# A change to a kernel

A Trainium2 kernel in raw Bass. Each change is traced through the code before it is run; then its result is given, and at the end why.

## The inputs

From the reference program:

~~~python
kernel_name = 'mk_sandwich_d1_jaxref_r8_9ef7e9'
~~~

The reference program's inputs, by name, type and shape:

~~~text
L0_attn_x: float32 [16, 512, 128]
L0_attn_w_qkv: float32 [384, 128]
L0_attn_b_qkv: float32 [384]
L0_attn_w_g1: float32 [8, 128]
L0_attn_b_g1: float32 [8]
L0_attn_w_g2: float32 [128, 8]
L0_attn_b_g2: float32 [128]
L0_attn_w_out: float32 [128, 128]
L0_attn_b_out: float32 [128]
L0_attn_ln_g: float32 [128]
L0_attn_ln_b: float32 [128]
L0_ffn_router_w: float32 [8, 128]
L0_ffn_rg: float32 [8, 128, 512]
L0_ffn_ru: float32 [8, 128, 512]
L0_ffn_rd: float32 [8, 512, 128]
L0_ffn_sg: float32 [128, 1024]
L0_ffn_su: float32 [128, 1024]
L0_ffn_sd: float32 [1024, 128]
~~~

## The kernel

This version passes the check below. Parts that the changes do not touch are left out, as marked.

~~~python
from contextlib import ExitStack
import concourse.bass as bass
from concourse import mybir
ALU = mybir.AluOpType
ACT = mybir.ActivationFunctionType
AX = mybir.AxisListType
F32 = mybir.dt.float32
F32R = mybir.dt.float32r
BF16 = mybir.dt.bfloat16
U32 = mybir.dt.uint32
ts = bass.ts
ds = bass.ds
P = 128
H = 128
LN_EPS = 1e-5
RMS_EPS = 1.1920929e-07
HEAD_DIM = 8
def build(nc, x, w_qkv_t, b_qkv, b_qkv_t, w_g1, b_g1, w_g2_t, b_g2, w_out_t, b_out, ln_g, ln_b,
          router_t, rg, ru, rd, sg, su, sd, out):
    B, N, _ = x.shape
    J = N // P
    E = rg.shape[0]
    IR = rg.shape[2]
    IS = sg.shape[1]
    CR = IR // P
    CS = IS // P
    CAP = max(int(1.25 * B * N / E), 1)
    SLOTS = E * CAP
    BLOCKS = [(a, min(N, CAP - a)) for a in range(0, CAP, N)]
    NBLK = len(BLOCKS)
    K = 2
    LAG = 3
    RING = 4
    slot_x = nc.dram_tensor("slot_x", [SLOTS, H], F32, kind="Internal").ap()
    slot_y = nc.dram_tensor("slot_y", [SLOTS + 1, H], F32, kind="Internal").ap()
    with ExitStack() as ctx:
        def sb(name, shape, dt=F32):
            return ctx.enter_context(nc.sbuf_tensor(name, shape, dt))
        def sem(name):
            return ctx.enter_context(nc.semaphore(name))
        bank = [ctx.enter_context(nc.psum_tensor(f"bank{i}", [P, 512], F32)) for i in range(8)]
        passed = sem("passed")
        def alone(eng):
            eng.sem_inc(passed, 1)
        def need(eng, s, count):
            if not isinstance(count, int) or count > 0:
                eng.wait_ge(s, count)
# ... lines 48 to 59 left out
        def expert_loads(e):
            return [(raw[:, 0:IR], rg[ds(e, 1)].rearrange("e p i -> p (e i)")),
                    (raw[:, IR:2 * IR], ru[ds(e, 1)].rearrange("e p i -> p (e i)")),
                    (raw[:, 2 * IR:3 * IR].rearrange("p (c h) -> p c h", h=H),
                     rd[ds(e, 1)].rearrange("e (c p) h -> p (e c) h", p=P))]
        rd_sum = sb("rd_sum", [P, IR // P])
        w_summed, w_centred = sem("w_summed"), sem("w_centred")
        def centre_rd(v, e):
            w = raw[:, 2 * IR:3 * IR].rearrange("p (c h) -> p c h", h=H)
            v.wait_ge(w_in, e * 48 + 48)
            v.reduce_sum(rd_sum[:, :], w, AX.X).then_inc(w_summed, 1)
            v.wait_ge(w_summed, e + 1)
            v.scalar_tensor_tensor(out=w, in0=rd_sum[:, :].rearrange("p (c o) -> p c o", o=1)
                                   .broadcast_to([P, CR, H]), scalar=-1.0 / H, in1=w,
                                   op0=ALU.mult, op1=ALU.add).then_inc(w_centred, 1)
        with ExitStack() as c1:
            def sb1(name, shape, dt=F32):
                return c1.enter_context(nc.sbuf_tensor("a_" + name, shape, dt))
# ... lines 78 to 97 left out
            ones_row = sb1("ones_row", [1, P])
            ones_r = sb1("ones_r", [1, P], F32R)
            wr = sb1("wr", [P, E])
            wr_hi = sb1("wr_hi", [P, E], F32R)
            wr_lo = sb1("wr_lo", [P, E], F32R)
            head_mask = sb1("head_mask", [P, H])
            identb = sb1("identb", [P, P], BF16)
            before = sb1("before", [P, P], BF16)
            onesb = sb1("onesb", [P, P], BF16)
            expert_id = sb1("expert_id", [P, J * E])
            expert_base = sb1("expert_base", [P, J * E])
            st = sb1("st", [P, J * 6])
            mv = sb1("mv", [P, J * 2])
            ve = sb1("ve", [P, 2 * J])
            rs = sb1("rs", [P, 2 * J])
            ve_o = sb1("ve_o", [P, J])
            rs_o = sb1("rs_o", [P, J])
            xn = sb1("xn", [P, N])
            xn_t = sb1("xn_t", [P, N])
            q_t = sb1("q_t", [P, N])
            ek_t = sb1("ek_t", [P, N])
            ek = sb1("ek", [P, N])
            tg = [sb1(f"tg{q}", [P, N]) for q in range(2)]
            kmax = sb1("kmax", [P, 1])
            kbias = sb1("kbias", [P, 1])
# ... lines 123 to 178 left out
            S = {n: sem(n) for n in names}
# ... lines 180 to 182 left out
            SCATTERS = 16 * K * J
            SHARED_1 = B // 2
            FILLS = SLOTS * H // P // 1024 + 1
# ... lines 186 to 190 left out
            def over_features(t):
                return t.rearrange("p (j o) -> p j o", o=1).broadcast_to([P, J, H])
            def steps(fori, step):
                for i in range(4):
                    step(i // 2, i, i % 2)
                with fori(2, B // 2 - 1) as h:
                    step(h, h * 2, 0)
                    step(h, h * 2 + 1, 1)
                for i in range(B - 2, B + 2):
                    step(i // 2, i, i % 2)
            def stages(i):
                if not isinstance(i, int):
                    return (True,) * 7
                return i < B, 1 <= i <= B, i >= 2, i >= 2, i + 1 < B, i + 2 < B, i >= 3
# ... lines 205 to 216 left out
                def load_x(i, q):
                    sp.dma_start(res[:, ds(i * N, N)],
                                 x[ds(i, 1)].rearrange("b (p j) h -> p (b j h)", p=P)).then_inc(x_in[q], 16)
# ... lines 220 to 227 left out
                def next_x(i, q):
                    sp.wait_ge(S["mv1"], i - 1)
                    load_x(i, q)
# ... lines 231 to 243 left out
            def _(g):
# ... lines 245 to 267 left out
                def power(dst, src, ready, done, n, width):
                    g.wait_ge(S[ready], n + 1)
                    g.tensor_tensor(dst[:, 0:width], src[:, 0:width], mhalf[:, 0:width], ALU.pow).then_inc(S[done], 1)
                def low(m, c):
                    g.wait_ge(S["hhi"], m * CS + c + 1)
                    need(g, S["down"], m * CS + c - RING + 1)
                    g.tensor_tensor(h_lo[c % RING][:, :], hid[c % 2], h_hi[c % RING][:, :].bitcast(F32),
                                    ALU.subtract).then_inc(S["hlo_odd"], 1)
                def scatter(q, cs):
                    for c in cs:
                        g.indirect_dma_start(
                            out=slot_x, out_offset=bass.IndirectOffsetOnAxis(ap=slot_now[q][:, c:c + 1], axis=0),
                            in_=tile_of(xf[q], c % J), in_offset=None,
                            bounds_check=SLOTS - 1, oob_is_err=False).then_inc(scattered[q], 16)
                def step(h, i, q):
                    attend, project, route, share, ahead, moments, routed = stages(i)
                    if isinstance(i, int) and i == 3:
                        g.wait_ge(S["filled"], 16 * FILLS)
                    if routed:
                        g.wait_ge(S["slot_now"], i - 2)
                        alone(g)
                        scatter(1 - q, range(0, 2))
                    if routed and not (isinstance(i, int) and i > B):
                        low(h - 1 - (1 - q), 4 * (1 - q) + 3)
                    if routed:
                        scatter(1 - q, range(2, 5))
                    if project:
                        power(rs3, ve3, "ve3", "rs3", i - 1, J)
                    if routed:
                        scatter(1 - q, range(5, 8))
                    if share and not (isinstance(i, int) and i >= B):
                        low(h - 1, 4 * q + 1)
                    if project:
                        power(rs4, ve4, "ve4", "rs4", i - 1, J)
                    if attend:
                        power(rs_o, ve_o, "ve_o", "rs_o", i, J)
                    power(rs, ve, "ve12", "rs12", i + 2, 2 * J)
                g.wait_ge(S["ident"], 7)
                for b in range(2):
                    power(rs, ve, "ve12", "rs12", b, 2 * J)
                steps(g.Fori, step)
                g.wait_ge(S["slot_now"], B)
                scatter((B - 1) % 2, range(K * J))
                for q in range(2):
                    g.wait_ge(scattered[q], SCATTERS * B // 2)
            @block.scalar
            def _(act):
                def copy(dst, src):
                    return nc.scalar.activation(dst, src, ACT.Copy)
                def squares_of(ready, n, ssq, done, scratch):
                    act.wait_ge(S[ready], n + 1)
                    for j in range(J):
                        o = nc.scalar.activation(tile_of(scratch, j), tile_of(oy_ps, j), ACT.Square,
                                                 accum_out=ssq[:, j:j + 1])
                    o.then_inc(S[done], 1)
                def silu(m, c):
                    act.wait_ge(S["gate"], m * CS + c + 1)
                    need(act, S["hid"], m * CS + c)
                    nc.scalar.activation(gated, gate_ps[:, :], ACT.Silu).then_inc(S["silu"], 1)
                def high(m, c):
                    act.wait_ge(S["hid"], m * CS + c + 1)
                    need(act, S["down"], m * CS + c - RING + 1)
                    copy(h_hi[c % RING][:, :], hid[c % 2]).then_inc(S["hhi"], 1)
                def shared_out(m):
                    act.wait_ge(S["down"], m * CS + CS)
                    need(act, S["yr_ps"], m)
                    copy(y_t[:, :], sy_ps[:, :]).then_inc(S["yt"], 1)
                def shared_rows(m):
                    act.wait_ge(S["yr_ps"], m + 1)
                    copy(shared[:, ds(m * N, N)], small_ps[:, :]).then_inc(S["yr"], 1)
                def weight_tanh(r):
                    act.wait_ge(S["dls"], r + 1)
                    nc.scalar.activation(tw[:, :], dls[:, :], ACT.Tanh, scale=0.5).then_inc(S["tanh_w"], 1)
                def high_shared(k):
                    copy(s_hi[:, k * IS:(k + 1) * IS], s_raw[:, k * IS:(k + 1) * IS]).then_inc(S["s_hi_done"], 1)
                def turn_xn(b):
                    act.wait_ge(S["xnT_ps"], b + 1)
                    need(act, S["g_in"], b)
                    copy(xn_t[:, :], turn_ps[:, :]).then_inc(S["xnT"], 1)
                def step(h, i, q):
                    attend, project, route, share, ahead, moments, routed = stages(i)
                    n, r, m, c = i - 1, i - 2, h - 1, 4 * q
                    later = not (isinstance(m, int) and m == 0)
                    if attend:
                        act.wait_ge(S["kbias"], i + 1)
                        nc.scalar.activation(ek_t[:, :], kg_ps[:, :], ACT.Exp, bias=kbias[:, 0:1], scale=1.0,
                                             accum_out=ksum[:, 0:1]).then_inc(S["exp"], 1)
                    if routed:
                        high(m if q == 1 else m - 1, 3 if q == 1 else CS - 1)
                    if project:
                        act.wait_ge(S["onT_ps"], n + 1)
                        nc.scalar.activation(oa, turn_ps[:, :], ACT.Identity, bias=lnb[:, 0:1],
                                             scale=lng[:, 0:1]).then_inc(S["oa"], 1)
                    if attend:
                        act.wait_ge(S["ekT_ps"], i + 1)
                        copy(ek[:, :], small_ps[:, :]).then_inc(S["ek"], 1)
                    if routed:
                        weight_tanh(r - 1)
                    if attend:
                        act.wait_ge(S["g_in"], i + 1)
                        nc.scalar.activation(tg[q][:, :], kg_ps[:, :], ACT.Tanh, bias=bg_half[:, 0:1],
                                             scale=0.5).then_inc(S["tanh_g"], 1)
                    if isinstance(i, int) and i == 0:
                        for k in range(2):
                            act.wait_ge(s_in[k], 16)
                            high_shared(k)
                    if share:
                        silu(m, c)
                    if project:
                        squares_of("y_ps", n, ssq_y, "ssq_y", ek_t)
                    if route:
                        act.wait_ge(S["lgt_ps"], r + 1)
                        copy(lgt[:, :], kg_ps[0:E, :]).then_inc(S["lgt"], 1)
# ... lines 381 to 384 left out
                    if share:
                        high(m, c)
                        silu(m, c + 1)
                    if ahead:
# ... lines 389 to 421 left out
            def _(v):
# ... lines 423 to 426 left out
                v.memset(takenb[:, :], 0.0).then_inc(S["setup_dve"], 1)
                v.memset(ve[:, :], 1.0).then_inc(S["setup_dve"], 1)
                def res_tile(b, j):
                    return res[:, ds(b * N + j * H, H)]
                def centre_sd():
                    w = s_raw[:, 2 * IS:3 * IS].rearrange("p (c h) -> p c h", h=H)
                    v.wait_ge(s_in[2], 16)
                    v.reduce_sum(sd_sum[:, :], w, AX.X).then_inc(S["sd_sums"], 1)
                    v.wait_ge(S["sd_sums"], 1)
                    v.scalar_tensor_tensor(out=w, in0=sd_sum[:, :].rearrange("p (c o) -> p c o", o=1)
                                           .broadcast_to([P, CS, H]), scalar=-1.0 / H, in1=w,
                                           op0=ALU.mult, op1=ALU.add).then_inc(S["sd_centred"], 1)
                def low_shared(k):
                    v.wait_ge(S["s_hi_done"], k + 1)
                    v.tensor_tensor(s_lo[:, k * IS:(k + 1) * IS], s_raw[:, k * IS:(k + 1) * IS],
                                    s_hi[:, k * IS:(k + 1) * IS].bitcast(F32), ALU.subtract).then_inc(S["s_lo_done"], 1)
                    v.wait_ge(S["s_lo_done"], k + 1)
                def hidden(m, c):
                    v.wait_ge(S["silu"], m * CS + c + 1)
                    v.wait_ge(S["up"], m * CS + c + 1)
                    need(v, S["hlo_odd" if c % 2 else "hlo_even"], m * (CS // 2) + c // 2)
                    v.tensor_tensor(hid[c % 2], gated, up_ps[:, :], ALU.mult).then_inc(S["hid"], 1)
                def low(m, c):
                    v.wait_ge(S["hhi"], m * CS + c + 1)
                    need(v, S["down"], m * CS + c - RING + 1)
                    v.tensor_tensor(h_lo[c % RING][:, :], hid[c % 2], h_hi[c % RING][:, :].bitcast(F32),
                                    ALU.subtract).then_inc(S["hlo_odd" if c % 2 else "hlo_even"], 1)
                def stats_of_x(b, q, loads):
                    v.wait_ge(x_in[q], loads * 16)
                    alone(v)
                    for j in range(J):
                        o = v.bn_stats(st[:, 6 * j:6 * j + 6], res_tile(b, j))
                    o.then_inc(S["stats1"], 1)
                def moments_of_x(b):
                    v.wait_ge(S["stats1"], b + 1)
                    need(v, S["xn"], b)
                    alone(v)
                    for j in range(J):
                        o = v.bn_aggr(mv[:, 2 * j:2 * j + 2], st[:, 6 * j:6 * j + 6])
                    o.then_inc(S["mv1"], 1)
                    v.wait_ge(S["mv1"], b + 1)
                    return v.tensor_scalar(ve[:, 0:J], var_of(mv), LN_EPS, None, ALU.add)
                def normalise_x(b):
                    v.wait_ge(S["rs12"], b + 1)
                    need(v, S["aT_ps"], b)
                    for j in range(J):
                        o = v.tensor_scalar(tile_of(xn, j), res_tile(b, j), mean_of(mv, j), rs[:, j:j + 1],
                                            ALU.subtract, ALU.mult)
                    o.then_inc(S["xn"], 1)
                def weights_of(r):
                    v.wait_ge(S["tanh_w"], r + 1)
                    v.tensor_scalar(wts[:, ds(r * K * J, J)], tw[:, :], 0.5, 0.5, ALU.mult, ALU.add)
                    v.tensor_scalar(wts[:, ds(r * K * J + J, J)], tw[:, :], -0.5, 0.5, ALU.mult,
                                    ALU.add).then_inc(S["wts"], 1)
                def logit_distance(r):
                    v.wait_ge(S["dl"], r + 1)
                    v.wait_ge(S["rs12"], r + 5)
                    v.tensor_tensor(dls[:, :], dl[:, :], rs[:, J:2 * J], ALU.mult).then_inc(S["dls"], 1)
                def sum_slots(r):
                    v.wait_ge(S["picked"], r + 1)
                    v.tensor_reduce(slotf[:, :], picked[:, :].rearrange("p (c e) -> p c e", e=E), AX.X,
                                    ALU.add).then_inc(S["slotf"], 1)
                def write_slots(r, q):
                    v.wait_ge(S["slotf"], r + 1)
                    v.tensor_scalar(slot_now[q][:, :], slotf[:, :], float(SLOTS), None,
                                    ALU.add).then_inc(S["slot_now"], 1)
                    v.tensor_scalar(slots[:, ds(r * K * J, K * J)], slotf[:, :], float(SLOTS), None,
                                    ALU.add).then_inc(S["slots"], 1)
                def step(h, i, q):
                    attend, project, route, share, ahead, moments, routed = stages(i)
                    n, r, m, c = i - 1, i - 2, h - 1, 4 * q
                    if attend:
                        v.wait_ge(S["k_in"], i + 1)
                        v.tensor_reduce(kmax[:, :], kg_ps[:, :], AX.X, ALU.max, negate=True).then_inc(S["kmax"], 1)
                    if attend:
                        v.wait_ge(S["kmax"], i + 1)
                        v.tensor_scalar(kbias[:, :], kmax[:, :], bqkv[:, 1:2], bqkv[:, 1:2], ALU.subtract,
                                        ALU.add).then_inc(S["kbias"], 1)
                    if routed:
                        logit_distance(r - 1)
                        low(m if q == 1 else m - 1, 2 if q == 1 else CS // 2 + 2)
                    if isinstance(i, int) and i > B:
                        low(m, 3)
                    if project:
                        v.wait_ge(S["oa"], n + 1)
                        v.wait_ge(S["tanh_g"], n + 1)
                        v.scalar_tensor_tensor(out=u, in0=tg[1 - q][:, :], scalar=1.0, in1=oa,
                                               op0=ALU.add, op1=ALU.mult).then_inc(S["u"], 1)
                    if attend:
                        v.wait_ge(S["exp"], i + 1)
                        v.reciprocal(rksum[:, :], ksum[:, :]).then_inc(S["rksum"], 1)
                    if routed:
                        weights_of(r - 1)
                    if attend:
                        v.wait_ge(S["aT_ps"], i + 1)
                        v.tensor_copy(a_t[:, :], small_ps[:, 0:H]).then_inc(S["aT"], 1)
                    if isinstance(i, int) and i == 2:
                        v.wait_ge(S["filled"], 16 * FILLS)
                    if share:
                        hidden(m, c)
                    if attend:
                        v.wait_ge(S["kv_ps"], i + 1)
                        v.scalar_tensor_tensor(out=kv[:, :], in0=small_ps[:, 0:H], scalar=rksum[:, 0:1],
                                               in1=bv_row[:, :], op0=ALU.mult, op1=ALU.add).then_inc(S["kvn"], 1)
                        v.wait_ge(S["kvn"], i + 1)
                        v.tensor_tensor_reduce(out=kvh[:, :], in0=kv[:, :], in1=head_mask[:, :], scale=1.0,
                                               scalar=0.0, op0=ALU.mult, op1=ALU.add,
                                               accum_out=kv_sum[:, 0:1]).then_inc(S["kvh"], 1)
                    if project:
                        v.wait_ge(S["ssq_y"], n + 1)
                        v.tensor_scalar(ve3[:, :], ssq_y[:, :], 1.0 / H, LN_EPS, ALU.mult,
                                        ALU.add).then_inc(S["ve3"], 1)
                    if attend:
                        v.wait_ge(S["kvh"], i + 1)
                        need(v, S["out_ps"], i)
                        v.scalar_tensor_tensor(out=kvm[:, :], in0=kv_sum[:, 0:1].broadcast_to([P, H]),
                                               scalar=-1.0 / H, in1=kvh[:, :], op0=ALU.mult,
                                               op1=ALU.add).then_inc(S["kvm"], 1)
                    if isinstance(i, int) and i < 2:
                        low_shared(0) if i == 0 else centre_sd()
                    if ahead:
                        normalise_x(i + 1)
                    if moments:
                        stats_of_x(i + 2, q, h + 2)
                    if route:
                        v.tensor_tensor(ms1[:, :], rs4[:, :], rs4[:, :], ALU.mult).then_inc(S["ms1"], 1)
                        v.wait_ge(S["ms1"], r + 1)
                        v.tensor_tensor(ms2[:, :], ms1[:, :], var_of(mv4), ALU.mult).then_inc(S["ms2"], 1)
                    if moments:
                        o = moments_of_x(i + 2)
                    if route:
                        v.wait_ge(S["ms2"], r + 1)
                        o = v.tensor_scalar(ve[:, J:2 * J], ms2[:, :], RMS_EPS, None, ALU.add)
                    o.then_inc(S["ve12"], 1)
                    if project:
                        v.wait_ge(S["rs3"], n + 1)
                        for j in range(J):
                            o = v.scalar_tensor_tensor(out=res_tile(n, j), in0=tile_of(oy_ps, j), scalar=rs3[:, j:j + 1],
                                                       in1=res_tile(n, j), op0=ALU.mult, op1=ALU.add)
                        o.then_inc(S["res"], 1)
                    if share:
                        hidden(m, c + 1)
                    if project:
                        v.wait_ge(S["res"], n + 1)
                        alone(v)
                        for j in range(J):
                            o = v.bn_stats(st4[:, 6 * j:6 * j + 6], res_tile(n, j))
                        o.then_inc(S["st4"], 1)
                    if share:
                        low(m, c)
                    if project:
                        v.wait_ge(S["st4"], n + 1)
                        alone(v)
                        for j in range(J):
                            o = v.bn_aggr(mv4[:, 2 * j:2 * j + 2], st4[:, 6 * j:6 * j + 6])
                        o.then_inc(S["mv4"], 1)
                    if route:
                        v.wait_ge(S["lg_ps"], r + 1)
                        v.tensor_copy(lg[:, :], kg_ps[:, 0:J * E]).then_inc(S["lg"], 1)
                    if project:
                        v.wait_ge(S["mv4"], n + 1)
                        v.tensor_scalar(ve4[:, :], var_of(mv4), LN_EPS, None, ALU.add).then_inc(S["ve4"], 1)
                    if share:
                        hidden(m, c + 2)
# ... lines 591 to 600 left out
                    if attend:
                        v.wait_ge(S["ssq_o"], i + 1)
                        v.tensor_scalar(ve_o[:, :], ssq_o[:, :], 1.0 / H, LN_EPS, ALU.mult,
                                        ALU.add).then_inc(S["ve_o"], 1)
                    if route:
                        v.wait_ge(S["top"], r + 1)
# ... lines 607 to 618 left out
                        v.wait_ge(S["oh"], r + 1)
                        v.tensor_tensor(mask[:, :], oh[:, 0:J * E], oh[:, J * E:], ALU.add).then_inc(S["mask"], 1)
                    if project:
                        v.wait_ge(S["rs4"], n + 1)
                        need(v, scattered[1 - q], SCATTERS * (h - 1 + q))
                        need(v, S["xfT_ps"], n - 1)
# ... lines 625 to 628 left out
                    if route:
                        v.wait_ge(S["mask"], r + 1)
                        v.tensor_reduce(newly[:, :], mask[:, :].rearrange("p (j e) -> p e j", e=E), AX.X,
                                        ALU.add).then_inc(S["newly"], 1)
                        v.wait_ge(S["rank_ps"], r + 1)
                        v.tensor_scalar(fits[:, :], kg_ps[:, 0:J * E], float(CAP), None, ALU.is_lt)
                        v.tensor_tensor(place[:, :], kg_ps[:, 0:J * E], expert_base[:, :],
                                        ALU.add).then_inc(S["place"], 1)
                        v.wait_ge(S["newly"], r + 1)
                        v.tensor_tensor(taken[:, :], taken[:, :], newly[:, :], ALU.add).then_inc(S["taken"], 1)
                        v.wait_ge(S["place"], r + 1)
                        v.tensor_tensor(placed[:, :], place[:, :], fits[:, :], ALU.mult).then_inc(S["placed"], 1)
                        v.wait_ge(S["taken"], r + 1)
                        v.tensor_copy(takenb[:, :], taken[:, :]).then_inc(S["takenb"], 1)
                        v.wait_ge(S["placed"], r + 1)
                        v.tensor_tensor(picked[:, :].rearrange("p (k c) -> p k c", k=K),
                                        placed[:, :].rearrange("p (o c) -> p o c", o=1).broadcast_to([P, K, J * E]),
                                        oh[:, :].rearrange("p (k c) -> p k c", k=K), ALU.mult).then_inc(S["picked"], 1)
                    if share:
                        hidden(m, c + 3)
                    if route:
                        sum_slots(r)
                    if attend:
                        v.wait_ge(S["rs_o"], i + 1)
                        need(v, S["onT_ps"], i)
                        v.tensor_tensor(jh(on), jh(oy_ps[:, :]), over_features(rs_o[:, :]),
                                        ALU.mult).then_inc(S["on"], 1)
                    if route:
                        write_slots(r, q)
                    if project:
                        v.wait_ge(S["xf_hi"], n + 1)
                        v.tensor_tensor(xf_lo[:, ds(n * N, N)], turn_ps[:, :], xf_hi[:, ds(n * N, N)].bitcast(F32),
                                        ALU.subtract).then_inc(S["xf_lo"], 1)
                v.wait_ge(S["ident"], 7)
                stats_of_x(0, 0, 1)
                moments_of_x(0).then_inc(S["ve12"], 1)
                normalise_x(0)
                stats_of_x(1, 1, 1)
                moments_of_x(1).then_inc(S["ve12"], 1)
                v.wait_ge(S["setup_act"], 2)
                v.tensor_tensor(wr_lo[:, :], wr[:, :], wr_hi[:, :].bitcast(F32), ALU.subtract).then_inc(S["setup_dve"], 1)
                v.reduce_sum(wo_sum[:, :], wo_half[:, :], AX.X).then_inc(S["wo_sums"], 1)
                v.reduce_sum(bo_sum[:, :], bo_row[:, :], AX.X).then_inc(S["wo_sums"], 1)
                v.wait_ge(S["wo_sums"], 2)
                v.scalar_tensor_tensor(out=wo_c[:, :], in0=wo_sum[:, 0:1].broadcast_to([P, H]), scalar=-1.0 / H,
                                       in1=wo_half[:, :], op0=ALU.mult, op1=ALU.add).then_inc(S["setup_dve"], 1)
                v.scalar_tensor_tensor(out=bo_c[:, :], in0=bo_sum[:, 0:1].broadcast_to([1, H]), scalar=-1.0 / H,
                                       in1=bo_row[:, :], op0=ALU.mult, op1=ALU.add).then_inc(S["bo_centred"], 1)
                v.wait_ge(S["bo_hi"], 2)
                v.tensor_tensor(bo_lo[:, :], bo_c[:, :], bo_hi[:, :].bitcast(F32),
                                ALU.subtract).then_inc(S["setup_dve"], 1)
                v.wait_ge(S["wg_psum"], 1)
                v.tensor_copy(wg[:, :], small_ps[:, 0:H]).then_inc(S["wg_copied"], 1)
                v.tensor_scalar(bg_half[:, :], small_ps[:, H:H + 1], bg2[:, 0:1], 0.5, ALU.add,
                                ALU.mult).then_inc(S["bg_ready"], 1)
                steps(v.Fori, step)
                logit_distance(B - 1)
# ... lines 686 to 690 left out
            def _(pe):
                mm = nc.tensor.matmul
                def transposes(dst, src):
                    for j in range(J):
                        o = nc.tensor.transpose(dst[:, j * P:(j + 1) * P], src[:, j * P:(j + 1) * P], ident[:, :])
                    return o
                def product(dst, wa, a_hi, a_lo, start, stop):
                    mm(dst, s_lo[:, wa:wa + P], a_hi, start=start, stop=False)
                    mm(dst, s_hi[:, wa:wa + P], a_lo, start=False, stop=False)
                    return mm(dst, s_hi[:, wa:wa + P], a_hi, start=False, stop=stop)
                def gate(m, c):
                    need(pe, S["silu"], m * CS + c)
                    product(gate_ps[:, :], c * P, xf_hi[:, ds(m * N, N)], xf_lo[:, ds(m * N, N)], True,
                            True).then_inc(S["gate"], 1)
                def up(m, c):
                    need(pe, S["hid"], m * CS + c)
                    product(up_ps[:, :], IS + c * P, xf_hi[:, ds(m * N, N)], xf_lo[:, ds(m * N, N)], True,
                            True).then_inc(S["up"], 1)
                def down(m, c):
                    pe.wait_ge(S["hlo_odd" if c % 2 else "hlo_even"], m * (CS // 2) + c // 2 + 1)
                    if c == 0:
                        need(pe, S["yt"], m)
                    product(sy_ps[:, :], 2 * IS + c * P, h_hi[c % RING][:, :], h_lo[c % RING][:, :],
                            c == 0, c == CS - 1).then_inc(S["down"], 1)
                def down_behind(m, c):
                    if c >= LAG:
                        down(m, c - LAG)
                    elif not (isinstance(m, int) and m == 0):
                        down(m - 1, CS + c - LAG)
                def shared_rows(m):
                    pe.wait_ge(S["yt"], m + 1)
                    transposes(small_ps, y_t).then_inc(S["yr_ps"], 1)
                def turn_xn(b):
                    pe.wait_ge(S["xn"], b + 1)
                    need(pe, S["oa"], b - 1)
                    need(pe, S["xnT"], b)
                    transposes(turn_ps, xn).then_inc(S["xnT_ps"], 1)
                def step(h, i, q):
                    attend, project, route, share, ahead, moments, routed = stages(i)
# ... lines 730 to 849 left out
        with ExitStack() as c2:
            def sb2(name, shape, dt=F32):
                return c2.enter_context(nc.sbuf_tensor(name, shape, dt))
            UPB = CR
            UPE = NBLK * CR
            W = CR * P
# ... lines 856 to 869 left out
            R = {n: sem(n) for n in names}
            x_in = [sem(f"r_x_in{q}") for q in range(2)]
            y_out = [sem(f"r_y_out{q}") for q in range(2)]
            PAIR = 2 * NBLK
            assert PAIR % 2 == 0 and NBLK * CR % RING == 0
            def size(k):
                return BLOCKS[k % NBLK][1]
            block = c2.enter_context(nc.Block())
            @block.sync
            def _(sp):
                def load_w(e):
                    for dst, src in expert_loads(e):
                        sp.dma_start(dst, src).then_inc(w_in, 16)
                def slot_rows(t, e, k):
                    a, n = BLOCKS[k % NBLK]
                    return t[ds(e * CAP + a, n)].rearrange("(p j) h -> p (j h)", p=P)
                def load_x(e, k):
                    sp.dma_start(xg[k % 2][:, 0:size(k)], slot_rows(slot_x, e, k)).then_inc(x_in[k % 2], 16)
                def store_y(m, k, cold):
                    sp.wait_ge(R["r_yr"], m * PAIR + k + 1)
                    sp.dma_start(slot_rows(slot_y, m * 2 + k // NBLK, k), y_rows[k % 2][:, 0:size(k)])\
                      .then_inc(y_out[k % 2], 16)
# ... lines 892 to 904 left out
                M = E // 2
# ... lines 906 to 915 left out
            def unit(m, c):
                return m * (2 * UPE) + c
            @block.scalar
            def _(act):
                def split_w(m, q, warm):
                    act.wait_ge(w_centred, m * 2 + q + 1)
                    if warm:
                        act.wait_ge(R["r_down"], unit(m - 1, (q + 1) * UPE))
                    nc.scalar.activation(w_hi[q][:, :], raw[:, :], ACT.Copy).then_inc(R["r_whi"], 1)
                def split_x(m, k, warm):
                    b = m * PAIR + k
                    act.wait_ge(R["r_xt_ps"], b + 1)
                    if warm or k >= 2:
                        act.wait_ge(R["r_up"], unit(m, (k - 1) * CR))
                    nc.scalar.activation(xt_hi[k % 2][:, 0:size(k)], xt_ps[:, 0:size(k)],
                                         ACT.Copy).then_inc(R["r_xt_hi"], 1)
                def silu(m, c, warm):
                    act.wait_ge(R["r_gate"], unit(m, c) + 1)
                    if warm or c >= 1:
                        act.wait_ge(R["r_hid"], unit(m, c))
                    n = size(c // CR)
                    nc.scalar.activation(gated[:, 0:n], gate_ps[c % 2][:, 0:n], ACT.Silu).then_inc(R["r_silu"], 1)
                def high(m, c, warm):
                    act.wait_ge(R["r_hid"], unit(m, c) + 1)
                    if warm or c >= RING:
                        act.wait_ge(R["r_down"], unit(m, c) - RING + 1)
                    n = size(c % (2 * UPE) // CR)
                    nc.scalar.activation(h_hi[c % RING][:, 0:n], hid[c % 2][:, 0:n], ACT.Copy).then_inc(R["r_hhi"], 1)
                def y_copy(m, k, warm):
                    b = m * PAIR + k
                    act.wait_ge(R["r_down"], b * CR + CR)
                    if warm or k >= 1:
                        act.wait_ge(R["r_yr_ps"], b)
                    n = size(k)
                    nc.scalar.activation(y_t[:, 0:n], y_ps[k % 2][:, 0:n], ACT.Copy).then_inc(R["r_yt"], 1)
# ... lines 951 to 975 left out
                M = E // 2
# ... lines 977 to 986 left out
                def low(m, c, warm):
                    g.wait_ge(R["r_hhi"], unit(m, c) + 1)
                    if warm or c >= RING:
                        g.wait_ge(R["r_down"], unit(m, c) - RING + 1)
                    n = size(c // CR)
                    g.tensor_tensor(h_lo[c % RING][:, 0:n], hid[c % 2][:, 0:n],
                                    h_hi[c % RING][:, 0:n].bitcast(F32), ALU.subtract).then_inc(R["r_hlo"], 1)
# ... lines 994 to 999 left out
            def _(v):
                def split_w(m, q, warm):
                    v.wait_ge(R["r_whi"], m * 2 + q + 1)
                    v.tensor_tensor(w_lo[q][:, :], raw[:, :], w_hi[q][:, :].bitcast(F32),
                                    ALU.subtract).then_inc(R["r_wlo"], 1)
                def split_x(m, k):
                    b = m * PAIR + k
                    v.wait_ge(R["r_xt_hi"], b + 1)
                    v.tensor_tensor(xt_lo[k % 2][:, 0:size(k)], xt_ps[:, 0:size(k)],
                                    xt_hi[k % 2][:, 0:size(k)].bitcast(F32), ALU.subtract).then_inc(R["r_xt_lo"], 1)
                def hidden(m, c, warm):
                    v.wait_ge(R["r_silu"], unit(m, c) + 1)
                    v.wait_ge(R["r_up"], unit(m, c) + 1)
                    if warm or c >= 2:
                        v.wait_ge(R["r_hlo"], unit(m, c) - 1)
                    n = size(c // CR)
                    v.tensor_tensor(hid[c % 2][:, 0:n], gated[:, 0:n], up_ps[c % 2][:, 0:n],
                                    ALU.mult).then_inc(R["r_hid"], 1)
                def y_copy(m, k, warm):
                    b = m * PAIR + k
                    v.wait_ge(R["r_yr_ps"], b + 1)
                    if warm or k >= 2:
                        v.wait_ge(y_out[k % 2], (m * (PAIR // 2) + k // 2) * 16)
                    n = size(k)
                    v.tensor_copy(y_rows[k % 2][:, 0:n], yr_ps[:, 0:n]).then_inc(R["r_yr"], 1)
# ... lines 1025 to 1044 left out
                M = E // 2
# ... lines 1046 to 1054 left out
            def _(pe):
                mm = nc.tensor.matmul
                def x_in_t(m, k, warm):
                    n = size(k)
                    half = m * (PAIR // 2) + k // 2
                    pe.wait_ge(x_in[k % 2], half * 16 + 16)
                    if warm or k >= 1:
                        pe.wait_ge(R["r_xt_lo"], m * PAIR + k)
                    for j in range(n // P):
                        o = nc.tensor.transpose(xt_ps[:, j * P:(j + 1) * P], xg[k % 2][:, j * P:(j + 1) * P],
                                                ident[:, :])
                    o.then_inc(R["r_xt_ps"], 1)
                def product(dst, q, wa, a_hi, a_lo, start, stop):
                    mm(dst, w_lo[q][:, wa:wa + P], a_hi, start=start, stop=False)
                    mm(dst, w_hi[q][:, wa:wa + P], a_lo, start=False, stop=False)
                    return mm(dst, w_hi[q][:, wa:wa + P], a_hi, start=False, stop=stop)
# ... lines 1071 to 1085 left out
                def down(m, c, warm):
                    k, q = c // CR, c // UPE
                    n = size(k)
                    pe.wait_ge(R["r_hlo"], unit(m, c) + 1)
                    if c % CR == 0 and (warm or k >= 2):
                        pe.wait_ge(R["r_yt"], m * PAIR + k - 1)
                    product(y_ps[k % 2][:, 0:n], q, 2 * W + (c % CR) * P, h_hi[c % RING][:, 0:n],
                            h_lo[c % RING][:, 0:n], c % CR == 0, c % CR == CR - 1).then_inc(R["r_down"], 1)
                def y_in_rows(m, k, warm):
                    b = m * PAIR + k
                    pe.wait_ge(R["r_yt"], b + 1)
                    if warm or k >= 1:
                        pe.wait_ge(R["r_yr"], b)
                    for j in range(size(k) // P):
                        o = nc.tensor.transpose(yr_ps[:, j * P:(j + 1) * P], y_t[:, j * P:(j + 1) * P],
                                                ident[:, :])
                    o.then_inc(R["r_yr_ps"], 1)
                def pair(m, first, last):
                    U = 2 * UPE
# ... lines 1105 to 1121 left out
                M = E // 2
# ... lines 1123 to 1131 left out
        with ExitStack() as c3:
            def sb3(name, shape, dt=F32):
                return c3.enter_context(nc.sbuf_tensor(name, shape, dt))
            HB = B // 2
# ... lines 1136 to 1140 left out
            KEPT, FRESH = 0, 1
# ... lines 1142 to 1152 left out
            Q = {n: sem(n) for n in names}
# ... lines 1154 to 1156 left out
            GATHERS = 16 * K * J
# ... lines 1158 to 1161 left out
            def _(sp):
                with sp.Fori(0, HB) as g:
                    for w in range(2):
                        sp.wait_ge(fin_done[w], g + 1)
                        sp.dma_start(out[ds(batch[w](g), 1)].rearrange("b (p j) h -> p (b j h)", p=P), fin[w][:, :])\
                          .then_inc(stored[w], 16)
                for w in range(2):
                    sp.wait_ge(stored[w], 16 * HB)
            @block.scalar
            def _(act):
                def copy(dst, src):
                    return nc.scalar.activation(dst, src, ACT.Copy)
                def silu(g, c):
                    act.wait_ge(Q["t_gate"], g * CS + c + 1)
                    need(act, Q["t_hid"], g * CS + c - 1)
                    nc.scalar.activation(gated[c % 2][:, :], gate_ps[c % 2][:, :], ACT.Silu).then_inc(Q["t_silu"], 1)
                def high(g, c):
                    act.wait_ge(Q["t_hid"], g * CS + c + 1)
                    need(act, Q["t_down"], g * CS + c - RING + 1)
                    copy(h_hi[c % RING][:, :], hid[c % 2][:, :]).then_inc(Q["t_hhi"], 1)
                def y_copy(g):
                    act.wait_ge(Q["t_down"], g * CS + CS)
                    need(act, Q["t_yr_ps"], g)
                    copy(y_t[:, :], y_ps[:, :]).then_inc(Q["t_yt"], 1)
                def squares_of(w, g):
                    act.wait_ge(z_done[w], g + 1)
                    for j in range(J):
                        o = nc.scalar.activation(tile_of(squares, j), tile_of(z[w], j), ACT.Square,
                                                 accum_out=ssq[w][:, j:j + 1])
                    o.then_inc(ssq_done[w], 1)
# ... lines 1192 to 1213 left out
            def _(gp):
                def gather(w, g, cs):
                    for c in cs:
                        gp.indirect_dma_start(out=tile_of(routed[w][c // J], c % J), out_offset=None, in_=slot_y,
                                              in_offset=bass.IndirectOffsetOnAxis(ap=idx[w][:, c:c + 1], axis=0),
                                              bounds_check=SLOTS, oob_is_err=False).then_inc(gathered[w], 16)
                def powers(n):
                    gp.wait_ge(Q["t_ve"], n)
                    gp.tensor_tensor(rs[:, :], ve[:, :], mhalf[:, 0:2 * J], ALU.pow).then_inc(Q["t_rs"], 1)
                def step(g, first):
                    for w in range(2):
                        gp.wait_ge(idx_set[w], g + 1)
                        if not first:
                            gp.wait_ge(z_done[w], g)
                        alone(gp)
                        gather(w, g, range(0, 2))
                        if w == KEPT and not first:
                            powers(g)
                        gather(w, g, range(2, K * J))
# ... lines 1233 to 1238 left out
            def _(v):
                def index(w, g):
                    need(v, gathered[w], g * GATHERS)
                    v.tensor_copy(idx[w][:, :], slots[:, ds(batch[w](g) * K * J, K * J)]).then_inc(idx_set[w], 1)
                def hidden(g, c):
                    v.wait_ge(Q["t_silu"], g * CS + c + 1)
                    v.wait_ge(Q["t_up"], g * CS + c + 1)
                    need(v, Q["t_hlo"], g * CS + c - 1)
                    v.tensor_tensor(hid[c % 2][:, :], gated[c % 2][:, :], up_ps[c % 2][:, :],
                                    ALU.mult).then_inc(Q["t_hid"], 1)
                def low(g, c):
                    v.wait_ge(Q["t_hhi"], g * CS + c + 1)
                    need(v, Q["t_down"], g * CS + c - RING + 1)
                    v.tensor_tensor(h_lo[c % RING][:, :], hid[c % 2][:, :], h_hi[c % RING][:, :].bitcast(F32),
                                    ALU.subtract).then_inc(Q["t_hlo"], 1)
                def mix_first(w, g):
                    v.wait_ge(gathered[w], g * GATHERS + GATHERS)
                    if w == FRESH:
                        v.wait_ge(Q["t_yr_ps"], g + 1)
                    need(v, fin_done[w], g)
                    for j in range(J):
                        part = tile_of(yr_ps, j) if w == FRESH else shared[:, ds(g * N + j * H, H)]
                        o = v.scalar_tensor_tensor(out=tile_of(z[w], j), in0=tile_of(routed[w][0], j),
                                                   scalar=wts[:, ds(batch[w](g) * K * J + j, 1)], in1=part,
                                                   op0=ALU.mult, op1=ALU.add)
                    o.then_inc(z_first[w], 1)
                def mix_second(w, g):
                    v.wait_ge(z_first[w], g + 1)
                    alone(v)
                    for j in range(J):
                        o = v.scalar_tensor_tensor(out=tile_of(z[w], j), in0=tile_of(routed[w][1], j),
                                                   scalar=wts[:, ds(batch[w](g) * K * J + J + j, 1)],
                                                   in1=tile_of(z[w], j), op0=ALU.mult, op1=ALU.add)
                    o.then_inc(z_done[w], 1)
                def variance(w, g):
                    v.wait_ge(ssq_done[w], g + 1)
                    return v.tensor_scalar(ve[:, w * J:(w + 1) * J], ssq[w][:, :], 1.0 / H, LN_EPS, ALU.mult, ALU.add)
                def final(w, g, powers):
                    v.wait_ge(Q["t_rs"], powers)
                    need(v, stored[w], g * 16)
                    alone(v)
                    for j in range(J):
                        o = v.scalar_tensor_tensor(out=tile_of(fin[w], j), in0=tile_of(z[w], j),
                                                   scalar=rs[:, w * J + j:w * J + j + 1],
                                                   in1=res[:, ds(batch[w](g) * N + j * H, H)],
                                                   op0=ALU.mult, op1=ALU.add)
                    o.then_inc(fin_done[w], 1)
# ... lines 1286 to 1314 left out
                index(KEPT, 0)
                v.memset(ve[:, :], 1.0).then_inc(Q["t_ones"], 1)
                step(0, True, False, False)
                step(1, False, True, False)
# ... lines 1319 to 1333 left out
                def product(dst, wa, a_hi, a_lo, start, stop):
                    mm(dst, s_lo[:, wa:wa + P], a_hi, start=start, stop=False)
                    mm(dst, s_hi[:, wa:wa + P], a_lo, start=False, stop=False)
                    return mm(dst, s_hi[:, wa:wa + P], a_hi, start=False, stop=stop)
                def gate_up(g, c):
                    b = batch[FRESH](g)
                    need(pe, Q["t_silu"], g * CS + c - 1)
                    a = (xf_hi[:, ds(b * N, N)], xf_lo[:, ds(b * N, N)])
                    product(gate_ps[c % 2][:, :], c * P, *a, True, True).then_inc(Q["t_gate"], 1)
                    need(pe, Q["t_hid"], g * CS + c - 1)
                    product(up_ps[c % 2][:, :], IS + c * P, *a, True, True).then_inc(Q["t_up"], 1)
                def down(g, c):
                    pe.wait_ge(Q["t_hlo"], g * CS + c + 1)
                    if c == 0:
                        need(pe, Q["t_yt"], g)
                    product(y_ps[:, :], 2 * IS + c * P, h_hi[c % RING][:, :], h_lo[c % RING][:, :],
                            c == 0, c == CS - 1).then_inc(Q["t_down"], 1)
                def y_in_rows(g):
                    pe.wait_ge(Q["t_yt"], g + 1)
                    need(pe, z_first[FRESH], g)
                    for j in range(J):
                        o = nc.tensor.transpose(yr_ps[:, j * P:(j + 1) * P], y_t[:, j * P:(j + 1) * P], ident[:, :])
                    o.then_inc(Q["t_yr_ps"], 1)
                def step(g, first):
                    for c in range(CS):
                        gate_up(g, c)
                        if c >= LAG:
                            down(g, c - LAG)
                        elif not first:
                            down(g - 1, CS + c - LAG)
                        if c == LAG and not first:
                            y_in_rows(g - 1)
# ... lines 1366 to 1372 left out
def kernel(**inputs):
# ... lines 1374 to 1399 left out
    args = [nc.dram_tensor(n, v.shape, F32, kind="ExternalInput").ap() for n, v in arrays.items()]
    out = nc.dram_tensor("out", arrays["x"].shape, F32, kind="ExternalOutput").ap()
# ... lines 1402 to 1405 left out
~~~

## The check

Each version is built for the chip and then run in the instruction-level simulator with its race detector on. The run must end, and the outputs must be finite and agree with the reference within bounds. A version can fail by a data race, a semaphore race, a deadlock, NaN or inf, wrong values, a read of memory that it has not written, or a refusal by the build. The simulator fills memory that was never written with NaN and refuses most reads of bytes that still belong to an earlier tile. The race detector takes semaphore waits and drains, with what follows from them, as order. Queue order serves between TensorE's matmuls and transposes, except in the row-tile case below; on another engine it does not order a compute instruction's write after an earlier compute instruction's read, whatever the distance. It also counts as data races, when nothing orders them, two engines on one PSUM bank and 32-partition quadrant, reads included; two matmuls from different row tiles of one tiling mode into one bank and quadrant; and two Pool instructions in which different Q7 cores both read or both write the same 16 partitions, the cores being counted from each operand's start partition. A wait on an engine's compute instruction covers its earlier compute instructions. Most reads of SBUF or PSUM bytes last written under another tensor's name are refused, padding included.

## Change 1, to the kernel above

~~~diff
--- before.py
+++ after.py
@@ -107,7 +107,7 @@
             expert_id = sb1("expert_id", [P, J * E])
             expert_base = sb1("expert_base", [P, J * E])
             st = sb1("st", [P, J * 6])
-            mv = sb1("mv", [P, J * 2])
+            mv = [sb1(f"mv{q}", [P, J * 2]) for q in range(2)]
             ve = sb1("ve", [P, 2 * J])
             rs = sb1("rs", [P, 2 * J])
             ve_o = sb1("ve_o", [P, J])
@@ -301,6 +301,8 @@
                         power(rs4, ve4, "ve4", "rs4", i - 1, J)
                     if attend:
                         power(rs_o, ve_o, "ve_o", "rs_o", i, J)
+                    if ahead:
+                        g.wait_ge(S["xn"], i + 2)
                     power(rs, ve, "ve12", "rs12", i + 2, 2 * J)
                 g.wait_ge(S["ident"], 7)
                 for b in range(2):
@@ -352,8 +354,6 @@
                         act.wait_ge(S["kbias"], i + 1)
                         nc.scalar.activation(ek_t[:, :], kg_ps[:, :], ACT.Exp, bias=kbias[:, 0:1], scale=1.0,
                                              accum_out=ksum[:, 0:1]).then_inc(S["exp"], 1)
-                    if routed:
-                        high(m if q == 1 else m - 1, 3 if q == 1 else CS - 1)
                     if project:
                         act.wait_ge(S["onT_ps"], n + 1)
                         nc.scalar.activation(oa, turn_ps[:, :], ACT.Identity, bias=lnb[:, 0:1],
@@ -361,6 +361,8 @@
                     if attend:
                         act.wait_ge(S["ekT_ps"], i + 1)
                         copy(ek[:, :], small_ps[:, :]).then_inc(S["ek"], 1)
+                    if routed:
+                        high(m if q == 1 else m - 1, 3 if q == 1 else CS - 1)
                     if routed:
                         weight_tanh(r - 1)
                     if attend:
@@ -457,20 +459,20 @@
                     for j in range(J):
                         o = v.bn_stats(st[:, 6 * j:6 * j + 6], res_tile(b, j))
                     o.then_inc(S["stats1"], 1)
-                def moments_of_x(b):
+                def moments_of_x(b, q):
                     v.wait_ge(S["stats1"], b + 1)
-                    need(v, S["xn"], b)
                     alone(v)
                     for j in range(J):
-                        o = v.bn_aggr(mv[:, 2 * j:2 * j + 2], st[:, 6 * j:6 * j + 6])
+                        o = v.bn_aggr(mv[q][:, 2 * j:2 * j + 2], st[:, 6 * j:6 * j + 6])
                     o.then_inc(S["mv1"], 1)
                     v.wait_ge(S["mv1"], b + 1)
-                    return v.tensor_scalar(ve[:, 0:J], var_of(mv), LN_EPS, None, ALU.add)
-                def normalise_x(b):
+                    need(v, S["rs12"], b)
+                    return v.tensor_scalar(ve[:, 0:J], var_of(mv[q]), LN_EPS, None, ALU.add)
+                def normalise_x(b, q):
                     v.wait_ge(S["rs12"], b + 1)
                     need(v, S["aT_ps"], b)
                     for j in range(J):
-                        o = v.tensor_scalar(tile_of(xn, j), res_tile(b, j), mean_of(mv, j), rs[:, j:j + 1],
+                        o = v.tensor_scalar(tile_of(xn, j), res_tile(b, j), mean_of(mv[q], j), rs[:, j:j + 1],
                                             ALU.subtract, ALU.mult)
                     o.then_inc(S["xn"], 1)
                 def weights_of(r):
@@ -507,11 +509,24 @@
                         low(m if q == 1 else m - 1, 2 if q == 1 else CS // 2 + 2)
                     if isinstance(i, int) and i > B:
                         low(m, 3)
+                    if moments:
+                        stats_of_x(i + 2, q, h + 2)
+                    if route:
+                        v.tensor_tensor(ms1[:, :], rs4[:, :], rs4[:, :], ALU.mult).then_inc(S["ms1"], 1)
+                        v.wait_ge(S["ms1"], r + 1)
+                        v.tensor_tensor(ms2[:, :], ms1[:, :], var_of(mv4), ALU.mult).then_inc(S["ms2"], 1)
                     if project:
                         v.wait_ge(S["oa"], n + 1)
                         v.wait_ge(S["tanh_g"], n + 1)
                         v.scalar_tensor_tensor(out=u, in0=tg[1 - q][:, :], scalar=1.0, in1=oa,
                                                op0=ALU.add, op1=ALU.mult).then_inc(S["u"], 1)
+                    if moments:
+                        o = moments_of_x(i + 2, q)
+                    if route:
+                        v.wait_ge(S["ms2"], r + 1)
+                        v.wait_ge(S["rs12"], i + 2)
+                        o = v.tensor_scalar(ve[:, J:2 * J], ms2[:, :], RMS_EPS, None, ALU.add)
+                    o.then_inc(S["ve12"], 1)
                     if attend:
                         v.wait_ge(S["exp"], i + 1)
                         v.reciprocal(rksum[:, :], ksum[:, :]).then_inc(S["rksum"], 1)
@@ -545,19 +560,7 @@
                     if isinstance(i, int) and i < 2:
                         low_shared(0) if i == 0 else centre_sd()
                     if ahead:
-                        normalise_x(i + 1)
-                    if moments:
-                        stats_of_x(i + 2, q, h + 2)
-                    if route:
-                        v.tensor_tensor(ms1[:, :], rs4[:, :], rs4[:, :], ALU.mult).then_inc(S["ms1"], 1)
-                        v.wait_ge(S["ms1"], r + 1)
-                        v.tensor_tensor(ms2[:, :], ms1[:, :], var_of(mv4), ALU.mult).then_inc(S["ms2"], 1)
-                    if moments:
-                        o = moments_of_x(i + 2)
-                    if route:
-                        v.wait_ge(S["ms2"], r + 1)
-                        o = v.tensor_scalar(ve[:, J:2 * J], ms2[:, :], RMS_EPS, None, ALU.add)
-                    o.then_inc(S["ve12"], 1)
+                        normalise_x(i + 1, 1 - q)
                     if project:
                         v.wait_ge(S["rs3"], n + 1)
                         for j in range(J):
@@ -661,10 +664,10 @@
                                         ALU.subtract).then_inc(S["xf_lo"], 1)
                 v.wait_ge(S["ident"], 7)
                 stats_of_x(0, 0, 1)
-                moments_of_x(0).then_inc(S["ve12"], 1)
-                normalise_x(0)
+                moments_of_x(0, 0).then_inc(S["ve12"], 1)
+                normalise_x(0, 0)
                 stats_of_x(1, 1, 1)
-                moments_of_x(1).then_inc(S["ve12"], 1)
+                moments_of_x(1, 1).then_inc(S["ve12"], 1)
                 v.wait_ge(S["setup_act"], 2)
                 v.tensor_tensor(wr_lo[:, :], wr[:, :], wr_hi[:, :].bitcast(F32), ALU.subtract).then_inc(S["setup_dve"], 1)
                 v.reduce_sum(wo_sum[:, :], wo_half[:, :], AX.X).then_inc(S["wo_sums"], 1)
~~~

### Trace

1. Hunks in order.
 - `mv` becomes a list of two `[P, J * 2]` SBUF tensors, `a_mv0` and `a_mv1`.
 - The Pool step gains `g.wait_ge(S["xn"], i + 2)` under `ahead`, before `power(rs, ve, "ve12", "rs12", i + 2, 2 * J)`.
 - ScalarE's `high(m if q == 1 else m - 1, ...)` under `routed` moves from before the `oa` activation to after the `ek` copy (`hid`, `h_hi`, `hhi`).
 - `moments_of_x` and `normalise_x` take `q`. `need(v, S["xn"], b)` is dropped, and `need(v, S["rs12"], b)` is added before the write of `ve[:, 0:J]`.
 - VectorE's stats, ms1/ms2, moments and ve writes move from after `normalise_x` to around `u`. The route half gains `v.wait_ge(S["rs12"], i + 2)`.
 - The prelude passes the indices 0 and 1.

2. Shapes and index parity. Scatter runs over `range(5, 8)` at the end, so K*J = 8, J = 4, N = 512; the chunk numbers give CS = 8. The added tensor costs 4*2*4 = 32 bytes per partition, which is small. In step i, moments fill `mv[q]` for batch i+2, and q = i mod 2 is that batch's parity. `normalise_x(i + 1, 1 - q)` reads the parity of i+1. The prelude writes mv[0] for batch 0 and mv[1] for batch 1. Step 0 normalises batch 1 from mv[1] and fills mv[0] with batch 2; step 1 normalises batch 2 from mv[0]. In the Fori body q is the literal 0 or 1 and i is h*2 or h*2+1, so parity holds. Each buffer is written under its own name before its first read.

3. Does dropping `need(v, S["xn"], b)` leave bn_aggr free to overwrite an mv still being read? In step i it writes `mv[q]`, last read by `normalise_x(i, ...)` in step i-1. Just before it stands `v.wait_ge(S["stats1"], b + 1)`, met only by this step's `bn_stats`, issued after that normalise on VectorE. A wait on a compute instruction covers earlier compute instructions of its engine, so the read is finished. For i = 0, `stats_of_x(2, ...)` follows `normalise_x(0, 0)` in the same way. The later reads, `var_of(mv[q])` and `mean_of(mv[q], j)`, lie behind `v.wait_ge(S["mv1"], b + 1)`.

4. Can `st` be overwritten while an aggregate reads it? The earlier `stats_of_x(i + 2, q, h + 2)` follows step i-1's bn_aggr on batch i+1, whose completion was waited on by `mv1 >= i + 2` inside `moments_of_x`. Closed.

5. Can `ve` change while Pool reads it? Prelude: ve12 = 1 after batch 0 and 2 after batch 1; step i brings it to i+3. Power n waits ve12 >= n+1 and raises rs12 to n+1. In step i the preceding reader is power i+1, finished at rs12 = i+2. `need(v, S["rs12"], b)` with b = i+2 demands exactly that. In the last steps, where moments is false, `v.wait_ge(S["rs12"], i + 2)` guards the other half. In the prelude, batch 1 waits rs12 >= 1. The initial `v.memset(ve[:, :], 1.0)` precedes batch 0's `mv1` wait on the same engine, so it is complete.

6. The ve12 increment now comes before `normalise_x(i + 1)`. Can Pool overwrite `rs` under it? `rs[:, j:j + 1]` must hold power i+1 during normalise, and Pool in step i writes power i+2. The new wait wants xn >= i+2, and `normalise_x(i + 1)` raises xn to i+2. Step 0: xn is 1 after the prelude, 2 after normalise_x(1); power 2 waits for 2. Step B-2: normalise_x(B-1) gives xn = B and the wait is B. From i = B-1 `ahead` is false and nothing normalises. Only VectorE increments xn in the printed lines. In the prelude, power 1 waits ve12 >= 2, issued after normalise_x(0).

7. The other half of `rs`: `logit_distance(r - 1)` at the head of step i waits rs12 >= (i-3)+5 = i+2 and reads power i+1. Power i+2 needs ve12 = i+3, incremented later in VectorE's same step, so that read is covered. After the loops, `logit_distance(B - 1)` needs rs12 = B+4; step B+1 runs power B+3, giving B+4.

8. Do ms1 and ms2 read the intended rs4 and mv4? In step i they need batch r = i-2. VectorE waited rs4 >= (i-2)+1 and mv4 >= i-1 in step i-1's project. The next power on rs4 waits ve4 >= i, incremented after ms2 in step i. The next bn_aggr into `mv4` comes after `v.wait_ge(S["ms2"], r + 1)`. Overwriting ms2 while step i-1's ve write reads it is the remaining hazard: from i = 3 the head's rs12 >= i+2 implies Pool saw ve12 >= i+2, so that read is done. At i = 2 there is no earlier use. ms1 is protected by the previous step's ms2 wait.

9. Does the earlier rs12 wait close a cycle? VectorE step i needs power i+1, at the end of Pool's step i-1. That needs only ve12 = i+2, xn = i+1 and Pool's earlier work, all served by VectorE in step i-1 and other engines. For i >= 3, `logit_distance` already waited this value at the head. i = 1 needs rs12 = 3, from Pool step 0 after ve_o of step 0; i = 2 needs 4, from Pool step 1, whose ve3, ve4 and ve_o come from VectorE step 1. Loads: batch i+2 is issued at mv1 >= i+1, reached in step i-2, so the earlier stats do not wait on themselves.

10. The moved `high`: does it lose an order for `oa` or `ek`? Previously its `hid` wait covered VectorE's step i-1 before `oa` was written. The old reader of `oa` is `u` of step i-1. The remaining `act.wait_ge(S["onT_ps"], n + 1)` depends on PE transposing `on` of i-1, which VectorE writes after that `u`. The `ek` copy waits `ekT_ps`, a transpose issued after the previous step's PE work; the Trainium skill states that matmuls complete in program order.

11. Can `high` now be too late, so that engines stall? It supplies chunk 3 or 7 to Pool's `low`. Pool stalls until ScalarE passes `ekT_ps` of step i, which needs `exp` and `kbias`; VectorE produces kbias at its head and needs only chunk 2 or 6 for its own low. Would PE want the delayed chunk first? With LAG = 3, `down_behind` takes chunk 3 at c+2 of the q = 1 step; the gate there needs silu c+1, which ScalarE issues after the ek copy in both versions. The order of PE's calls in `step` is left out, so that half rests on the printed lag. hhi still rises in chunk order, since the moved call precedes `high(m, c)`. At i = B+1 neither attend nor project holds, and VectorE's `low(m, 3)` receives it normally.

12. Does `hid[1]` survive the delay? Its next writer, `hidden(m, c + 1)`, waits hlo_odd, incremented by Pool's low, which itself waits hhi from the moved high. `h_hi` reuse keeps its `down` wait inside `high`. Closed.

13. `o` before `o.then_inc(S["ve12"], 1)` is set by moments at i = 0, 1 and by route from i = 2, so one increment per step remains. No new operand touches PSUM; Pool gains only a wait.

14. Forecast: it should pass. The riskiest access is Pool's overwrite of `rs` beside `normalise_x`, closed by `g.wait_ge(S["xn"], i + 2)`; the parity of `mv` and `need(v, S["rs12"], b)` close the others. The remaining doubt is PE's unprinted order against the later `high`.

Verdict before the run: it passes the check (chance of passing: 87 in 100).

### Result

The version passed the check.

## Why change 1 passed

A near version failed with a data race:

~~~text
RaceCondition: Single-core race (core 0)
WRITE(a_ve) without proper synchronization with prior op READ(a_ve) which is Pool instruction #19, but this WRITE is only synchronized with Pool instructions through #18.
Prior Instruction I-149 :  PL TensorTensor wait:S[ve12]>=2 out=[dt.float32@a_rs_set:[[8, 128], [1, 8]]] in=[dt.float32@a_ve_set:[[8, 128], [1, 8]], dt.float32@mhalf_set:[[12, 128], [1, 8]]] op=AluOpType.pow  update:S[rs12]++1
[cut]
~~~

From that version to this one:

~~~diff
--- before.py
+++ after.py
@@ -467,4 +467,5 @@
                     o.then_inc(S["mv1"], 1)
                     v.wait_ge(S["mv1"], b + 1)
+                    need(v, S["rs12"], b)
                     return v.tensor_scalar(ve[:, 0:J], var_of(mv[q]), LN_EPS, None, ALU.add)
                 def normalise_x(b, q):
@@ -524,4 +525,5 @@
                     if route:
                         v.wait_ge(S["ms2"], r + 1)
+                        v.wait_ge(S["rs12"], i + 2)
                         o = v.tensor_scalar(ve[:, J:2 * J], ms2[:, :], RMS_EPS, None, ALU.add)
                     o.then_inc(S["ve12"], 1)
~~~

The place that could most easily break is `ve`. VectorE writes it, and Pool reads it whole: `power(rs, ve, "ve12", "rs12", i + 2, 2 * J)`. The change moves these writes ahead of `normalise_x`. Before it, `normalise_x(i + 1)` stood earlier in the step, and its `v.wait_ge(S["rs12"], b + 1)`, with b = i+1, showed that power i+1 had finished reading `ve`. From i = B-1 on no normalise runs; there `logit_distance(r - 1)` at the step's head waits for the same count, i+2.

With the writes moved up, steps 0 to 2 have neither wait in front of them. `need(v, S["rs12"], b)` with b = i+2, and `v.wait_ge(S["rs12"], i + 2)` on the route half, restore the order.

The near version lacks just these two lines. Its message names a WRITE of `a_ve` against Pool's read in the `pow` that waits `S[ve12]>=2` and updates `rs12`: power 1, from Pool's prelude. The write was ordered only through Pool #18, while the read is #19. The unordered write is likely step 0's `ve[:, 0:J]` for batch 2; the message does not print it. The rule, from the message and the check: a write must be ordered by waits after another engine's earlier read.

On a chip. No chip run of this version is shown, and a pass in the simulator leaves that open.

The trace in hindsight. The forecast was right. Step 5 decided it: power i+1 is the previous reader of `ve`, it ends at `rs12` = i+2, and both added waits ask for that count. The near version's message bears this out for power 1, before step 0's write; it does not test the route half's wait, since route does not run before i = 2. Step 6 rightly closed the mirror risk on `rs` with `g.wait_ge(S["xn"], i + 2)`. Steps 10 and 11 rested partly on PE's left-out `step`, for the source of `onT_ps` and `ekT_ps` and the order of PE's calls; the pass settles in the simulator the doubt about the later `high`.

To carry over. When a write is moved ahead of a block, list the semaphore waits inside that block and check, from the first trips on, whether one of them ordered the write after another engine's read of the same buffer.
